# A change to a kernel

A Trainium2 kernel in raw Bass. Each change is traced through the code before it is run; then its result is given, and at the end why.

## The inputs

From the reference program:

~~~python
kernel_name = 'mk_flamingo_gated_d1_seqx_r4_84b567'
~~~

The reference program's inputs, by name, type and shape:

~~~text
x: float32 [32, 256, 256]
ctx_1024: float32 [32, 77, 256]
mask_BxS2_ik0: int32 [32, 77]
g_xattn: float32 [1]
g_ffn: float32 [1]
L0_xattn_Wq: float32 [256, 256]
L0_xattn_bq: float32 [256]
L0_xattn_Wk: float32 [256, 256]
L0_xattn_bk: float32 [256]
L0_xattn_Wv: float32 [256, 256]
L0_xattn_bv: float32 [256]
L0_xattn_Wfc: float32 [256, 256]
L0_xattn_bfc: float32 [256]
L0_ffn_gate_kernel: float32 [256, 8]
L0_ffn_w0_kernel: float32 [8, 256, 512]
L0_ffn_w1_kernel: float32 [8, 256, 512]
L0_ffn_wo_kernel: float32 [8, 512, 256]
~~~

## The kernel

This version passes the check below. Parts that the changes do not touch are left out, as marked.

~~~python
from contextlib import ExitStack
import concourse.bass as bass
from concourse import mybir
F32 = mybir.dt.float32
BF16 = mybir.dt.bfloat16
F32R = mybir.dt.float32r
I32 = mybir.dt.int32
U32 = mybir.dt.uint32
ALU = mybir.AluOpType
ACT = mybir.ActivationFunctionType
AX_X = mybir.AxisListType.X
P = 128
EPS = 1e-5
MASKED = -1e10
TOP_K = 2
ROW = 2
def flamingo_gated_layer(nc, x, ctx_in, mask, g_xattn, g_ffn, Wq, bq, Wk, bk, Wv, bv, Wfc, bfc,
                         gate_kernel, w0, w1, wo, out):
    B, S, D = x.shape
    K2 = ctx_in.shape[1]
    HD = 16
    H = D // HD
    QT = S // P
    NT = B * QT
    DC = D // P
    E, _, F = w0.shape
    FC = F // P
    scale = float(HD) ** -0.5
    assert QT == 2 and DC == 2 and B % 4 == 0
# ... lines 30 to 37 stand in the diff
    CH = -(-HK // P)
# ... lines 39 to 44 stand in the diff
    RW = D + ROW
    routed = nc.dram_tensor("routed_rows", [(E * REGION + SPARE) * P, RW], F32, kind="Internal").ap()
    x_t = x.rearrange("b (t p) d -> b p t d", p=P)
# ... lines 48 to 50 left out
    QW = 2 * F + FC // DC * D
    FR = QW // F
    assert FR == 3 and FC // DC * D == F and NQ == B // 2
    EARLY = 2 * DC
    split_w = nc.dram_tensor("split_weights", [NQ, P, 2 * QW], F32, kind="Internal").ap()
    with ExitStack() as ctx, ExitStack() as attention:
        memory = ctx
        def sb(name, shape, dt=F32):
            return memory.enter_context(nc.sbuf_tensor(name, shape, dt))
        def ps(name, shape, dt=F32):
            return ctx.enter_context(nc.psum_tensor(name, shape, dt))
        def sem(name):
            return ctx.enter_context(nc.semaphore(name))
        ident = sb("ident", [P, P])
# ... lines 65 to 69 left out
        eid = sb("eid", [P, 4], I32)
        ewt = sb("ewt", [P, 4])
# ... lines 72 to 78 stand in the diff
        gate_sb = sb("gate_sb", [P, DC, E])
        bias = sb("bias", [P, 3, DC])
        bfc_rows = sb("bfc_rows", [P, D])
        gates = sb("gates", [P, 2])
        tanhg = sb("tanhg", [P, 2])
# ... lines 84 to 94 stand in the diff
        head_lt = sb("head_lt", [P, CH, H])
        head_of = sb("head_of", [P, CH, 3])
        token_id = sb("token_id", [P, NT])
        token_i = sb("token_i", [P, NT], I32)
        expert_i = sb("expert_i", [P, 2, E], I32)
        expert_f = sb("expert_f", [P, 2, E])
        half_neg = sb("half_neg", [P, 2])
        neg_one = sb("neg_one", [P, 1])
        region0 = sb("region0", [P, E])
        pad_rows = sb("pad_rows", [P, RW])
        pad_i = sb("pad_i", [P, 1], I32)
        xb = sb("xb", [P, 2, QT, D])
        xg = sb("xg", [P, 2, QT, D])
        cb = sb("cb", [K2, 2, D])
        xn = sb("xn", [P, QT, D])
        xnT = sb("xnT", [P, DC, S])
# ... lines 111 to 122 stand in the diff
        mx = sb("mx", [P, 2, H])
        neg_mx = sb("neg_mx", [P, 2, H - S_FULL * HB])
        rden = sb("rden", [P, H])
        on = sb("on", [P, D])
# ... lines 127 to 153 left out
        base = sb("base", [P, E])
# ... lines 155 to 162 left out
        one_e = sb("one_e", [P, E])
        tend = sb("tend", [P, E])
        skip = sb("skip", [P, E])
        tile_i = sb("tile_i", [P, MOE_T], I32)
        tile_f = sb("tile_f", [P, MOE_T])
        past = sb("past", [P, MOE_T, E])
# ... lines 169 to 175 stand in the diff
        w_all = sb("w_all", [P, NQ, 2, FR, F], F32R)
        banks4 = ps("banks4", [P, 4, 512])
        psS, psK, psY = banks4[:, 0:3], banks4[:, 3], banks4[:, 3, D:2 * D]
        psT = ps("psT", [P, 512])
        psG = ps("psG", [P, 512])
        psA = ps("psA", [P, 512])
        psB = ps("psB", [P, 512])
        raw_in, const_in, mask_in, gates_in = sem("raw_in"), sem("const_in"), sem("mask_in"), sem("gates_in")
        raw_w, w_lo, w_hi, split_out, w_in = sem("raw_w"), sem("w_lo"), sem("w_hi"), sem("split_out"), sem("w_in")
        gate_in, x_in, ctx_in_s = sem("gate_in"), [sem("x_in0"), sem("x_in1")], [sem("ctx_in0"), sem("ctx_in1")]
        x1_out, pad_out, scattered = [sem("x1_out0"), sem("x1_out1")], sem("pad_out"), [sem(f"scattered{j}") for j in range(4)]
# ... lines 187 to 199 stand in the diff
        oT_ps, oT_sb, y_ps, x1_done = sem("oT_ps"), sem("oT_sb"), sem("y_ps"), sem("x1_done")
        stat2, mvar2, eps2, rstd2, xn2_done = sem("stat2"), sem("mvar2"), sem("eps2"), sem("rstd2"), sem("xn2_done")
        n2T_ps, n2T_sb, g_ps, r_ps = sem("n2T_ps"), sem("n2T_sb"), sem("g_ps"), sem("r_ps")
        l_cp, l_max, l_idx, l_idf, l_oh, l_any, gap_done = (
            sem(n) for n in ("l_cp", "l_max", "l_idx", "l_idf", "l_oh", "l_any", "gap_done"))
        egap_done, w_sum, w_rec, w_one, w_done = (sem(n) for n in ("egap_done", "w_sum", "w_rec", "w_one", "w_done"))
# ... lines 206 to 210 left out
        et_in, etT_ps, etT_hi, etT_lo, h0_ps, h1_ps = [sem("et_in0"), sem("et_in1")], sem("etT_ps"), sem("etT_hi"), sem("etT_lo"), sem("h0_ps"), sem("h1_ps")
        hs_done, hg_done, hgT_ps, hgT_hi, hgT_lo, ey_ps, ey_done, eid_done, added = (
            sem(n) for n in ("hs_done", "hg_done", "hgT_ps", "hgT_hi", "hgT_lo", "ey_ps", "ey_done", "eid_done", "added"))
        CONST_LOADS = 1 + 3 * 2
        N_IOTA = 8
# ... lines 216 to 229 stand in the diff
            for u in range(unroll):
                body(u, u, 0)
            with eng.Fori(1, turns) as it:
                for u in range(unroll):
                    body(it * unroll + u, u, it)
            for u in range(n - turns * unroll):
                body(turns * unroll + u, u, turns)
        def known(v, least):
            return not isinstance(v, int) or v >= least
        def below(v, end):
            return not isinstance(v, int) or v < end
        def after(eng, *waits):
            for done, v in waits:
                eng.wait_ge(done, v)
            if waits:
                eng.sem_inc(passed[eng.engine], 1)
        def pad_experts(eng, experts):
            eng.wait_ge(tab, 1)
            for e in experts:
                r = eng.value_load(base_i[0:1, e:e + 1], min_val=e * REGION * P, max_val=e * REGION * P + NT * P)
                eng.dma_start(routed[bass.ds(r, P), :], pad_rows[:]).then_inc(pad_out, 16)
# ... lines 251 to 271 stand in the diff
                    sp.dma_start(w_raw[:, n], rows_[bass.ds(q * P, P), :]).then_inc(raw_w, 16)
                rows_ = wo.rearrange("e k d -> (e k) d")
                src = rows_[bass.ds(q * 2 * P, 2 * P), :].rearrange("(o p) d -> p o d", o=2)
                sp.dma_start(w_raw[:, 2].rearrange("p (o d) -> p o d", o=2), src).then_inc(raw_w, 16)
            def store_piece(q):
                sp.wait_ge(w_lo, FR * (q + 1))
                dst = split_w[q] if isinstance(q, int) else split_w[bass.ds(q, 1)].rearrange("o p n -> p (o n)")
                sp.dma_start(dst, w_part[:].rearrange("p s r f -> p (s r f)").bitcast(F32)).then_inc(split_out, 16)
            def fetch_part(q, part):
                if q or part:
# ... lines 282 to 305 stand in the diff
                if early:
                    fetch_part(u * DC + 1, 0)
                    fetch_part(u * DC + 1, 1)
            batches(sp, batch)
# ... lines 310 to 324 left out
        def _(gp):
            gp.memset(ident[:], 0.0).then_inc(iota_done, 1)
            gp.wait_ge(iota_done, 1)
            gp.affine_select(out=ident[:], in_=ident[:], compare_op=ALU.not_equal, fill=1.0, base=0,
                             pattern=[[-1, P]], channel_multiplier=1).then_inc(ident_done, 1)
            gp.iota(head_i[:], [[P, CH], [-K2, H]], base=0, channel_multiplier=1).then_inc(iota_done, 1)
            gp.iota(own_i[:], [[-HD, HC]], base=0, channel_multiplier=1).then_inc(iota_done, 1)
            gp.iota(token_i[:], [[P, NT]], base=0, channel_multiplier=1).then_inc(iota_done, 1)
            gp.iota(expert_i[:], [[0, 2], [1, E]], base=0, channel_multiplier=0).then_inc(iota_done, 1)
            gp.iota(tile_i[:], [[1, MOE_T]], base=0, channel_multiplier=0).then_inc(iota_done, 1)
            gp.iota(pad_i[:], [[0, 1]], base=NT * P, channel_multiplier=1).then_inc(iota_done, 1)
            gp.memset(upper[:], 1.0).then_inc(iota_done, 1)
# ... lines 337 to 342 stand in the diff
                gp.tensor_scalar(neg1[:], mv1[:, :, 0], 0.0, -1.0, ALU.add, ALU.mult).then_inc(eps1, 1)
                if known(b, 1):
                    gp.wait_ge(xn_done, QT * b)
                gp.wait_ge(eps1, 2 * (b + 1))
# ... lines 347 to 370 stand in the diff
                gp.tensor_scalar(ve2[:], mv2[:, 1:2], EPS, 1.0, ALU.add, ALU.mult).then_inc(eps2, 1)
                gp.tensor_scalar(neg2[:], mv2[:, 0:1], 0.0, -1.0, ALU.add, ALU.mult).then_inc(eps2, 1)
# ... lines 373 to 390 left out
            def scatter(i, u4):
                after(gp, (slot_done, i + 1), (w_done, i + 1), (row_copy, i + 1), (row_id, i + 1))
                for k in range(TOP_K):
                    gp.indirect_dma_start(out=routed, out_offset=bass.IndirectOffsetOnAxis(ap=slot[:, u4, k:k + 1], axis=0),
                                          in_=rows[:, u4, k, :], in_offset=None).then_inc(scattered[u4], 16)
            def split_low(q, r):
# ... lines 397 to 416 stand in the diff
                        weigh(i - 3, (u4 - 3) % 4)
# ... lines 418 to 459 left out
        def _(act):
# ... lines 461 to 474 left out
            def ctx_evac(b):
                act.wait_ge(ctxT_ps, b + 1)
                if known(b, 1):
                    act.wait_ge(v_nat, b)
                act.copy(ctxT[:].rearrange("p c k -> p (c k)"), psK[:, 0:DC * K2]).then_inc(ctxT_sb, 1)
            def norm_1(b, u):
                act.wait_ge(rstd1, b + 1)
                if known(b, 1):
                    act.wait_ge(xT_ps, b)
                for t in range(QT):
                    act.activation(xn[:, t], xb[:, u, t], ACT.Identity, bias=shift1[:, t:t + 1], scale=rs1[:, t:t + 1]).then_inc(xn_done, 1)
# ... lines 486 to 495 stand in the diff
                if known(i, 1) and g == 0:
                    act.wait_ge(o_ps, i)
                act.copy(probT[:, c0:c1].rearrange("p c q -> p (c q)"), psT[:, 0:(c1 - c0) * P]).then_inc(t_sb, 1)
            def exp_scores(i, t):
                act.wait_ge(s_neg, i + 1)
                for j, h in enumerate(range(S_FULL * HB, H)):
                    act.activation(prob[:, t, h * K2:(h + 1) * K2], psS[:, S_FULL, j * K2:(j + 1) * K2], ACT.Exp,
                                   bias=neg_mx[:, t, j:j + 1], scale=scale).then_inc(s_heads, 1)
# ... lines 504 to 536 left out
            def v_first(b):
                act.wait_ge(v_nat, b + 1)
                act.copy(vparts[:, 0], psA[0:K2, 0:D]).then_inc(v_part, 1)
            norm_1(0, 0)
# ... lines 541 to 554 stand in the diff
                    t_evac(i, 1)
                    if known(i, 1):
# ... lines 557 to 567 stand in the diff
                        n2_evac(i - 2)
                    if t == 0 or more:
                        exp_scores(i + 1, 1 - t)
                    if known(i, 2):
                        copy_row(i - 2, (u4 - 2) % 4)
# ... lines 573 to 586 stand in the diff
            norm_2(NT - 2, 0, 2, LOOPS - 1)
# ... lines 588 to 627 left out
        @block.vector
# ... lines 629 to 639 stand in the diff
                    dve.wait_ge(rstd1, b)
                for t in range(QT):
                    dve.bn_stats(st1[:, t], xb[:, u, t]).then_inc(stat1, 1)
                after(dve, (stat1, QT * (b + 1)))
                for t in range(QT):
                    dve.bn_aggr(mv1[:, t], st1[:, t]).then_inc(mvar1, 1)
# ... lines 646 to 693 stand in the diff
            def k_split(b, part):
                dve.wait_ge(k_raw, DC * (b + 1))
                if part == 0:
                    dve.tensor_copy(kT2[:, 0], kT[:]).then_inc(k_hi, 1)
                else:
                    dve.wait_ge(k_hi, b + 1)
                    dve.tensor_tensor(kT2[:, 1], kT[:], kT2[:, 0].bitcast(F32), ALU.subtract).then_inc(k_sb, 1)
            def v_split(b, part):
                if part == 0:
                    dve.wait_ge(v_part, 3 * b + 1)
                    dve.tensor_tensor(vrest[:], psA[0:K2, 0:D], vparts[:, 0], ALU.subtract).then_inc(v_rest, 1)
                elif part == 1:
                    dve.wait_ge(v_rest, b + 1)
                    dve.tensor_copy(vparts[:, 1], vrest[:]).then_inc(v_part, 1)
                else:
                    dve.wait_ge(v_part, 3 * b + 2)
                    dve.tensor_tensor(vparts[:, 2], vrest[:], vparts[:, 1], ALU.subtract).then_inc(v_part, 1)
            def v_evac(b, u):
                dve.wait_ge(v_ps, b + 1)
                dve.tensor_tensor(vbd[:, u, :, :, 0:HD].rearrange("p c h d -> p (c h) d"),
                                  psA[:, 0:CH * 3 * HD].rearrange("p (n d) -> p n d", d=HD),
                                  head_of[:].rearrange("p c (h o) -> p (c h) o", o=1).to_broadcast([P, CH * 3, HD]), ALU.mult).then_inc(v_sb, 1)
            split = S_FULL * HB
            S_PARTS = [(psS[:, 0:S_FULL, 0:HB * K2].rearrange("p n (h k) -> p n h k", k=K2), 0, S_FULL, HB),
                       (psS[:, S_FULL:S_FULL + 1, 0:(H - split) * K2].rearrange("p n (h k) -> p n h k", k=K2), split, 1, H - split)]
            def s_largest(i, t, part):
                dve.wait_ge(s_ps, i + 1)
                sv, h0, n, k = S_PARTS[part]
# ... lines 722 to 770 left out
            def place(i, u4):
                dve.tensor_tensor(picked[:], chosen[:], pos[:].rearrange("p (o e) -> p o e", o=1).to_broadcast([P, TOP_K, E]), ALU.mult).then_inc(pick_done, 1)
                dve.wait_ge(pick_done, i + 1)
                dve.tensor_reduce(slotf[:], picked[:], AX_X, ALU.add).then_inc(slotf_done, 1)
                dve.wait_ge(slotf_done, i + 1)
                dve.tensor_copy(slot[:, u4], slotf[:]).then_inc(slot_done, 1)
                dve.wait_ge(base_done, i + 1)
# ... lines 778 to 833 stand in the diff
                        place(i - 3, (u4 - 3) % 4)
# ... lines 835 to 898 left out
        def _(pe):
            pe.wait_ge(ident_done, 2)
            pe.wait_ge(raw_in, 16 * 4)
            for n in range(4):
                for c in range(DC):
# ... lines 904 to 910 stand in the diff
                    pe.wait_ge(k_raw, DC * b)
                for c in range(DC):
                    m = pe.transpose(psK[:, c * K2:(c + 1) * K2], cb[:, u, c * P:(c + 1) * P], ident[0:K2, 0:K2])
                m.then_inc(ctxT_ps, 1)
            def keys(b):
                pe.wait_ge(ctxT_sb, b + 1)
                for a in range(2):
                    for c in range(DC):
                        m = pe.matmul(psK[:, a * K2:(a + 1) * K2], wT["wk"][:, c, a * P:(a + 1) * P], ctxT[:, c], start=(c == 0), stop=(c == DC - 1))
                m.then_inc(k_ps, 1)
            def x_T(b):
                pe.wait_ge(xn_done, QT * (b + 1))
                if known(b, 1):
                    pe.wait_ge(v_sb, b)
                for c in range(DC):
                    for t in range(QT):
                        m = pe.transpose(psA[:, c * S + t * P:c * S + (t + 1) * P], xn[:, t, c * P:(c + 1) * P], ident[:])
                m.then_inc(xT_ps, 1)
            def queries(b, a):
                pe.wait_ge(xT_sb, b + 1)
                for c in range(DC):
                    m = pe.matmul(psA[:, a * S:(a + 1) * S], wT["wq"][:, c, a * P:(a + 1) * P], xnT[:, c], start=(c == 0), stop=(c == DC - 1))
                if a == DC - 1:
                    m.then_inc(q_ps, 1)
            def values(b):
                pe.wait_ge(q_lo, DC * (b + 1))
                for c in range(DC):
                    m = pe.matmul(psA[0:K2, 0:D], ctxT[:, c], wT["wv"][:, c], start=(c == 0), stop=(c == DC - 1))
                m.then_inc(v_nat, 1)
            def flatten_values(b):
                pe.wait_ge(v_part, 3 * (b + 1))
                for j in range(CH):
                    s = P * j % K2
                    h = first_head[j]
# ... lines 945 to 965 stand in the diff
                if g == 0:
# ... lines 967 to 1008 left out
            def rank(i):
                pe.wait_ge(l_any, i + 1)
                pe.matmul(psG[:, D + E:D + 2 * E], upper[:], chosen_any[:], start=True, stop=True)
                pe.matmul(psG[:, D + 2 * E:D + 3 * E], ones[:], chosen_any[:], start=True, stop=True).then_inc(r_ps, 1)
            pe.wait_ge(wT_sb, 4)
            ctx_T(0, 0, 0)
            x_T(0)
            keys(0)
# ... lines 1017 to 1077 stand in the diff
            project(NT - 1)
            n2_T(NT - 2, 2)
# ... lines 1080 to 1093 left out
            def weight(e, c, part, run, first=0, n=F):
                at = ((c * 2 + part) * FR + run) * F + first
# ... lines 1096 to 1157 left out
def kernel(**inputs):
# ... lines 1159 to 1168 left out
    B, S, D = inputs["x"].shape
# ... lines 1170 to 1173 left out
~~~

## The check

Each version is built for the chip and then run in the instruction-level simulator with its race detector on. The run must end, and the outputs must be finite and agree with the reference within bounds. A version can fail by a data race, a semaphore race, a deadlock, NaN or inf, wrong values, a read of memory that it has not written, or a refusal by the build. The simulator fills memory that was never written with NaN and refuses most reads of bytes that still belong to an earlier tile. The race detector takes semaphore waits and drains, with what follows from them, as order. Queue order serves between TensorE's matmuls and transposes, except in the row-tile case below; on another engine it does not order a compute instruction's write after an earlier compute instruction's read, whatever the distance. It also counts as data races, when nothing orders them, two engines on one PSUM bank and 32-partition quadrant, reads included; two matmuls from different row tiles of one tiling mode into one bank and quadrant; and two Pool instructions in which different Q7 cores both read or both write the same 16 partitions, the cores being counted from each operand's start partition. A wait on an engine's compute instruction covers its earlier compute instructions. Most reads of SBUF or PSUM bytes last written under another tensor's name are refused, padding included.

## Change 1, to the kernel above

~~~diff
--- before.py
+++ after.py
@@ -30,8 +30,6 @@
     HB = 512 // K2
     HC = P // HD
     S_BANKS = [(n, h, min(HB, H - h)) for n, h in enumerate(range(0, H, HB))]
-    S_PIECES = [(n, c, max(h, c * HC), min(h + k, (c + 1) * HC)) for n, h, k in S_BANKS for c in range(DC)
-                if max(h, c * HC) < min(h + k, (c + 1) * HC)]
     S_FULL = H // HB
     assert len(S_BANKS) == 3 and S_FULL == 2
     HK = H * K2
@@ -39,6 +37,13 @@
     first_head = [min(P * c // K2, H - 3) for c in range(CH)]
     VW = HD + 1
     T_GROUPS = [(0, 4), (4, 8), (8, CH)]
+    PR = 2 * HD
+    NP = H // 2
+    PC = P // PR
+    MASK_ROW = 3 * PR
+    STACK = MASK_ROW + 1
+    STACKED = ((0, 0), (0, 1), (1, 0))
+    assert HB % 2 == 0 and PC * DC == NP and STACK <= P
     REGION = NT + 1
     MOE_T = NT * TOP_K + E - 1
     SPARE = MOE_T - NT * TOP_K
@@ -72,7 +77,9 @@
         etT = sb("etT", [P, 2, 2, DC, P], F32R)
         hgT = sb("hgT", [P, 2, FC, P], F32R)
         memory = attention
-        sb("early_weights", [P, EARLY * 2 * QW])
+        early_w = sb("early_weights", [P, EARLY * 2 * QW])
+        raw = early_w[:, 0:4 * DC * D].rearrange("p (n c d) -> p n c d", n=4, c=DC)
+        masked = early_w[0:1, 4 * DC * D:4 * DC * D + B * K2]
         w_raw = sb("w_raw", [P, FR, F])
         w_part = sb("w_part", [P, 2, FR, F], F32R)
         wT = {n: sb(f"{n}T", [P, DC, D]) for n in ("wk", "wq", "wv", "wfc")}
@@ -84,11 +91,11 @@
         upper = sb("upper", [P, P], BF16)
         ones = sb("ones", [P, P], BF16)
         valid = sb("valid", [P, B * K2], BF16)
-        masked = sb("masked", [P, B * K2], BF16)
         own_i = sb("own_i", [P, HC], I32)
         own_f = sb("own_f", [P, HC])
         own_lt = sb("own_lt", [P, HC])
         own = sb("own", [P, HC])
+        own2 = sb("own2", [P, 2])
         pick_key = sb("pick_key", [K2, 3 * K2], BF16)
         head_i = sb("head_i", [P, CH, H], I32)
         head_f = sb("head_f", [P, CH, H])
@@ -111,12 +118,12 @@
         ctxT = sb("ctxT", [P, DC, K2])
         vparts = sb("vparts", [K2, 3, D], BF16)
         vrest = sb("vrest", [K2, D])
-        qT = sb("qT", [P, 2, 2, DC, S], F32R)
+        qT = sb("qT", [P, 2, DC, S], F32R)
+        q_stack = sb("q_stack", [P, 2, NP, S], F32R)
         kT = sb("kT", [P, DC, K2])
         kT2 = sb("kT2", [P, 2, DC, K2], F32R)
-        kbd = sb("kbd", [P, 2, 2, DC, HC, K2], F32R)
-        share = sb("share", [P, P], BF16)
-        mrow = sb("mrow", [P, 2, K2], BF16)
+        kbd = sb("kbd", [P, 2, DC, 2, K2], F32R)
+        k_stack = sb("k_stack", [P, 2, NP, 2, K2], F32R)
         vbd = sb("vbd", [P, 2, CH, 3, VW])
         prob = sb("prob", [P, 2, CH * P])
         probT = sb("probT", [P, CH, P])
@@ -169,7 +176,6 @@
         texp = sb("texp", [P, MOE_T])
         texp2 = sb("texp2", [P, MOE_T])
         tblk = sb("tblk", [P, MOE_T])
-        raw = sb("raw", [P, 4, DC, D])
         mask_sb = prob[:].rearrange("p t n -> p (t n)").bitcast(I32)[:, 0:B * K2]
         attention.close()
         memory = ctx
@@ -187,13 +193,15 @@
         iota_done, ident_done, dv_const = sem("iota_done"), sem("ident_done"), sem("dv_const")
         wT_ps, wT_sb, tanh_done, valid_done = sem("wT_ps"), sem("wT_sb"), sem("tanh_done"), sem("valid_done")
         stat1, mvar1, eps1, rstd1, xn_done = sem("stat1"), sem("mvar1"), sem("eps1"), sem("rstd1"), sem("xn_done")
-        xg_done, kbd_done, mrow_done = sem("xg_done"), sem("kbd_done"), sem("mrow_done")
+        xg_done, kbd_done = sem("xg_done"), sem("kbd_done")
         ctxT_ps, ctxT_sb, xT_ps, xT_sb = sem("ctxT_ps"), sem("ctxT_sb"), sem("xT_ps"), sem("xT_sb")
         k_ps, k_sb, q_ps, q_sb, v_ps, v_sb = (sem(n) for n in ("k_ps", "k_sb", "q_ps", "q_sb", "v_ps", "v_sb"))
         q_lo, k_raw, k_hi = sem("q_lo"), sem("k_raw"), sem("k_hi")
         half_done = sem("half_done")
         neg1_done, neg2_done = sem("neg1_done"), sem("neg2_done")
         v_nat, v_part, v_rest = sem("v_nat"), sem("v_part"), sem("v_rest")
+        xr_in = [sem("xr_in0"), sem("xr_in1")]
+        q_in, k_in, ones_done = [sem("q_in0"), sem("q_in1")], [sem("k_in0"), sem("k_in1")], sem("ones_done")
         s_ps, s_max, s_sub, p_done = sem("s_ps"), sem("s_max"), sem("s_sub"), sem("p_done")
         s_neg, s_heads = sem("s_neg"), sem("s_heads")
         t_ps, t_sb, o_ps, o_rec, o_sb = sem("t_ps"), sem("t_sb"), sem("o_ps"), sem("o_rec"), sem("o_sb")
@@ -216,14 +224,16 @@
         UNR = 2
         LOOPS = B // UNR
         PEELED = 2
+        Q_LANDED = 16 * len(STACKED) * PC
+        K_LANDED = 16 * (len(STACKED) * PC + 1)
         def batches(eng, body):
             for b in range(PEELED * UNR):
                 body(b, b % UNR, b // UNR)
-            with eng.Fori(PEELED, LOOPS - 1) as it:
+            with eng.Fori(PEELED, LOOPS - PEELED) as it:
                 for u in range(UNR):
                     body(it * UNR + u, u, it)
-            for u in range(UNR):
-                body(B - UNR + u, u, LOOPS - 1)
+            for b in range(B - PEELED * UNR, B):
+                body(b, b % UNR, b // UNR)
         def tiles(eng, body, n=MOE_T, unroll=4):
             turns = n // unroll
             assert n - turns * unroll >= 2
@@ -251,21 +261,52 @@
         block = ctx.enter_context(nc.Block())
         @block.sync
         def _(sp):
-            def load_batch(b, u):
-                sp.dma_start(xb[:, u], x_t[b] if isinstance(b, int) else x_t[bass.ds(b, 1)].rearrange("o p t d -> p (o t) d")).then_inc(x_in[u], 16)
-                sp.dma_start(cb[:, u], ctx_in[b] if isinstance(b, int) else ctx_in[bass.ds(b, 1)].rearrange("o k d -> k (o d)")).then_inc(ctx_in_s[u], 16)
-            sp.dma_start(xb[:, 0], x_t[0]).then_inc(x_in[0], 16)
-            sp.dma_start(cb[:, 0], ctx_in[0]).then_inc(ctx_in_s[0], 16)
+            def rows_of(src, b, pattern):
+                return src[b] if isinstance(b, int) else src[bass.ds(b, 1)].rearrange(pattern)
+            def load_x(b, u):
+                sp.dma_start(xb[:, u], rows_of(x_t, b, "o p t d -> p (o t) d")).then_inc(x_in[u], 16)
+            def load_ctx(b, u):
+                sp.dma_start(cb[:, u], rows_of(ctx_in, b, "o k d -> k (o d)")).then_inc(ctx_in_s[u], 16)
+            def load_residual(b, u):
+                if known(b, 2):
+                    after(sp, (x1_done, QT * (b - 1)))
+                sp.dma_start(xg[:, u], rows_of(x_t, b, "o p t d -> p (o t) d")).then_inc(xr_in[u], 16)
+            def stack_keys(b, u):
+                after(sp, (kbd_done, 2 * (b + 1)), *([(s_ps, QT * (b - 1))] if known(b, 2) else []))
+                for r, (_, part) in enumerate(STACKED):
+                    for j in range(PC):
+                        sp.dma_start(k_stack[r * PR:(r + 1) * PR, u, j::PC].rearrange("p c s k -> p c (s k)").bitcast(F32),
+                                     kbd[j * PR:(j + 1) * PR, part].rearrange("p c s k -> p c (s k)").bitcast(F32)).then_inc(k_in[u], 16)
+                sp.dma_start(k_stack[MASK_ROW:STACK, u].rearrange("p n s k -> p (n s) k").bitcast(F32),
+                             masked[:, bass.ds(b * K2, K2)].rearrange("p (o k) -> p o k", o=1).to_broadcast([1, H, K2])).then_inc(k_in[u], 16)
+            def stack_queries(b, u):
+                for done, want in ((q_sb, 0), (q_lo, 1)):
+                    after(sp, (done, DC * (b + 1)), *([(s_ps, QT * (b - 1))] if known(b, 2) else []))
+                    for r, (part, _) in enumerate(STACKED):
+                        if part == want:
+                            for j in range(PC):
+                                sp.dma_start(q_stack[r * PR:(r + 1) * PR, u, j::PC].bitcast(F32), qT[j * PR:(j + 1) * PR, part].bitcast(F32)).then_inc(q_in[u], 16)
+            load_x(0, 0)
+            load_ctx(0, 0)
             for n, w in enumerate((Wk, Wq, Wv, Wfc)):
                 sp.dma_start(raw[:, n], w.rearrange("(c p) d -> p c d", p=P)).then_inc(raw_in, 16)
-            load_batch(1, 1)
+            load_x(1, 1)
+            load_ctx(1, 1)
             sp.dma_start(gate_sb[:], gate_kernel.rearrange("(c p) e -> p c e", p=P)).then_inc(gate_in, 16)
-            sp.wait_ge(dv_const, 1)
-            sp.dma_start(out[NT * P:NT * P + P, :], pad_rows[:, 0:D]).then_inc(pad_out, 16)
+            load_residual(0, 0)
+            after(sp, (xn_done, QT))
+            load_x(2, 0)
+            after(sp, (ctxT_ps, 1))
+            load_ctx(2, 0)
             sp.wait_ge(dv_const, 2)
-            for s in range(SPARE):
-                t0 = (E * REGION + s) * P
-                sp.dma_start(routed[t0:t0 + P, :], pad_rows[:]).then_inc(pad_out, 16)
+            stack_keys(0, 0)
+            stack_queries(0, 0)
+            after(sp, (xn_done, QT * 2))
+            load_x(3, 1)
+            after(sp, (ctxT_ps, 2))
+            load_ctx(3, 1)
+            stack_keys(1, 1)
+            stack_queries(1, 1)
             def load_piece(q):
                 for n, w in enumerate((w0, w1)):
                     rows_ = w.rearrange("e k f -> (e k) f")
@@ -282,24 +323,35 @@
                     sp.wait_ge(w_in, 16 * (2 * q + part))
                 sp.dma_start(w_all[:, q, part].rearrange("p r f -> p (r f)").bitcast(F32), split_w[q][:, part * QW:(part + 1) * QW]).then_inc(w_in, 16)
             load_piece(0)
+            sp.dma_start(out[NT * P:NT * P + P, :], pad_rows[:, 0:D]).then_inc(pad_out, 16)
+            for s in range(SPARE):
+                t0 = (E * REGION + s) * P
+                sp.dma_start(routed[t0:t0 + P, :], pad_rows[:]).then_inc(pad_out, 16)
             def store_x1(i, slot_):
                 sp.wait_ge(x1_done, i + 1)
                 dst = out[i * P:(i + 1) * P, :] if isinstance(i, int) else out[bass.ds(i * P, P), :]
                 sp.dma_start(dst, x1[:, slot_]).then_inc(x1_out[slot_], 16)
             def batch(b, u, n):
-                if below(b, B - 2):
-                    after(sp, (xn_done, QT * (b + 1)))
-                    after(sp, (xg_done, QT * (b + 1)))
-                    after(sp, (ctxT_ps, b + 1))
-                    load_batch(b + 2, u)
+                more, more2, more4 = below(b, B - 1), below(b, B - 2), below(b, B - 4)
+                if more4:
+                    after(sp, (xn_done, QT * (b + 3)))
+                    load_x(b + 4, u)
+                    after(sp, (ctxT_ps, b + 3))
+                    load_ctx(b + 4, u)
+                if more2:
+                    stack_keys(b + 2, u)
+                    stack_queries(b + 2, u)
                 if u == 0 and known(n, 1):
                     store_piece(n - 1)
                     load_piece(n)
                 early = not below(b, B - UNR)
                 if known(b, 1):
                     store_x1(b * QT - 1, 1)
+                if more:
+                    load_residual(b + 1, 1 - u)
                 if early:
                     sp.wait_ge(split_out, 16 * (LOOPS - 1))
+                    sp.wait_ge(k_in[1], K_LANDED * LOOPS)
                     fetch_part(u * DC, 0)
                     fetch_part(u * DC, 1)
                 store_x1(b * QT, 0)
@@ -337,6 +389,7 @@
             gp.wait_ge(iota_done, N_IOTA)
             gp.affine_select(out=upper[:], in_=upper[:], compare_op=ALU.is_gt, fill=0.0, base=0,
                              pattern=[[1, P]], channel_multiplier=-1).then_inc(ident_done, 1)
+            gp.memset(q_stack[MASK_ROW:STACK].bitcast(F32), 1.0).then_inc(ones_done, 1)
             def rstd_1(b):
                 after(gp, (mvar1, QT * (b + 1)))
                 gp.tensor_scalar(ve1[:], mv1[:, :, 1], EPS, 1.0, ALU.add, ALU.mult).then_inc(eps1, 1)
@@ -347,24 +400,22 @@
                 gp.tensor_tensor(rs1[:], ve1[:], half_neg[:], ALU.pow).then_inc(neg1_done, 1)
                 gp.wait_ge(neg1_done, b + 1)
                 gp.tensor_tensor(shift1[:], neg1[:], rs1[:], ALU.mult).then_inc(rstd1, 1)
-            def spread_keys(b, u):
-                after(gp, *([(s_ps, QT * (b - 1))] if known(b, 2) else []))
-                gp.tensor_copy(mrow[:, u], masked[:, bass.ds(b * K2, K2)]).then_inc(mrow_done, 1)
-                gp.wait_ge(k_sb, b + 1)
-                for a, c in ((a, c) for a in range(2) for c in range(DC)):
-                    gp.tensor_tensor(kbd[:, u, a, c], kT2[:, a, c].bitcast(F32).rearrange("p (o k) -> p o k", o=1).to_broadcast([P, HC, K2]),
-                                     own[:].rearrange("p (h o) -> p h o", o=1).to_broadcast([P, HC, K2]), ALU.mult).then_inc(kbd_done, 1)
+            def spread_keys(b, landed):
+                after(gp, (k_sb, b + 1), *landed)
+                for a in range(2):
+                    gp.tensor_tensor(kbd[:, a], kT2[:, a].bitcast(F32).rearrange("p c (o k) -> p c o k", o=1).to_broadcast([P, DC, 2, K2]),
+                                     own2[:].rearrange("p (o s l) -> p o s l", o=1, l=1).to_broadcast([P, DC, 2, K2]), ALU.mult).then_inc(kbd_done, 1)
             def residual(b, u, n):
-                gp.wait_ge(x_in[u], 16 * (n + 1))
-                if known(b, 2):
-                    gp.wait_ge(x1_done, QT * (b - 1))
+                gp.wait_ge(xr_in[u], 16 * (n + 1))
                 for t in range(QT):
-                    gp.tensor_tensor(xg[:, u, t], xb[:, u, t], bfc_rows[:], ALU.add).then_inc(xg_done, 1)
+                    gp.tensor_tensor(xg[:, u, t], xg[:, u, t], bfc_rows[:], ALU.add).then_inc(xg_done, 1)
             gp.wait_ge(half_done, 1)
             rstd_1(0)
             rstd_1(1)
             gp.wait_ge(dv_const, 2)
-            spread_keys(0, 0)
+            spread_keys(0, [])
+            rstd_1(2)
+            spread_keys(1, [(k_in[0], K_LANDED)])
             residual(0, 0, 0)
             def rstd_2(i):
                 after(gp, (mvar2, i + 1))
@@ -397,20 +448,20 @@
                 after(gp, (w_hi, FR * q + r + 1))
                 gp.tensor_tensor(w_part[:, 1, r], w_raw[:, r], w_part[:, 0, r].bitcast(F32), ALU.subtract).then_inc(w_lo, 1)
             def batch(b, u, n):
-                more, more2 = below(b, B - 1), below(b, B - 2)
+                more, more2, more3 = below(b, B - 1), below(b, B - 2), below(b, B - 3)
                 for t in range(QT):
                     i = b * QT + t
                     u4 = u * QT + t
-                    if t == 0 and more:
-                        spread_keys(b + 1, 1 - u)
+                    if t == 0 and more2:
+                        spread_keys(b + 2, [(k_in[1 - u], K_LANDED * (n + u + 1))])
                     if known(i, 4):
                         scatter(i - 4, u4)
                     if t == 0 and known(i, 1):
                         rstd_2(i - 1)
                     if t == 1 and more:
                         residual(b + 1, 1 - u, n + u)
-                    if t == 0 and more2:
-                        rstd_1(b + 2)
+                    if t == 0 and more3:
+                        rstd_1(b + 3)
                     if known(i, 2):
                         number_rows(i - 2, (u4 - 2) % 4)
                     if known(i, 3):
@@ -486,10 +537,12 @@
             def x_evac(b):
                 act.wait_ge(xT_ps, b + 1)
                 act.copy(xnT[:].rearrange("p c s -> p (c s)"), psA[:]).then_inc(xT_sb, 1)
-            def q_evac(b, u):
+            def q_evac(b, landed):
                 act.wait_ge(q_ps, b + 1)
+                for done, v in landed:
+                    act.wait_ge(done, v)
                 for a in range(DC):
-                    act.activation(qT[:, u, 0, a], psA[:, a * S:(a + 1) * S], ACT.Identity, bias=bias[:, 0, a:a + 1]).then_inc(q_sb, 1)
+                    act.activation(qT[:, 0, a], psA[:, a * S:(a + 1) * S], ACT.Identity, bias=bias[:, 0, a:a + 1]).then_inc(q_sb, 1)
             def t_evac(i, g):
                 c0, c1 = T_GROUPS[g]
                 act.wait_ge(t_ps, 3 * i + g + 1)
@@ -541,14 +594,19 @@
             ctx_evac(0)
             x_evac(0)
             norm_1(1, 1)
-            q_evac(0, 0)
+            q_evac(0, [])
             v_first(0)
             ctx_evac(1)
+            x_evac(1)
+            norm_1(2, 0)
+            q_evac(1, [(q_in[0], Q_LANDED)])
             exp_scores(0, 0)
-            x_evac(1)
+            v_first(1)
+            ctx_evac(2)
             t_evac(0, 0)
+            x_evac(2)
             def batch(b, u, n):
-                more, more2 = below(b, B - 1), below(b, B - 2)
+                more, more2, more3 = below(b, B - 1), below(b, B - 2), below(b, B - 3)
                 for t in range(QT):
                     i = b * QT + t
                     u4 = u * QT + t
@@ -557,11 +615,11 @@
                         o_evac(i - 1)
                     if known(i, 2):
                         norm_2(i - 2, t, (u4 - 2) % 4, n if u4 >= 2 else n - 1)
-                    if t == 0 and more:
-                        q_evac(b + 1, 1 - u)
+                    if t == 0 and more2:
+                        q_evac(b + 2, [(q_in[1 - u], Q_LANDED * (n + u + 1))])
                     t_evac(i, 2)
-                    if t == 1 and more2:
-                        norm_1(b + 2, u)
+                    if t == 1 and more3:
+                        norm_1(b + 3, 1 - u)
                     if known(i, 3):
                         exp_gap(i - 3)
                     if known(i, 2):
@@ -573,14 +631,14 @@
                         l_evac(i - 2)
                     if u4 >= 4 - FR:
                         split_high(n, u4 - (4 - FR))
-                    if t == 1 and more2:
-                        x_evac(b + 2)
-                    if t == 0 and more:
-                        v_first(b + 1)
+                    if t == 1 and more3:
+                        x_evac(b + 3)
+                    if t == 0 and more2:
+                        v_first(b + 2)
                     if t == 0 or more:
                         t_evac(i + 1, 0)
-                    if t == 0 and more2:
-                        ctx_evac(b + 2)
+                    if t == 0 and more3:
+                        ctx_evac(b + 3)
             batches(act, batch)
             o_evac(NT - 1)
             exp_gap(NT - 3)
@@ -629,11 +687,14 @@
         def _(dve):
             dve.memset(half_neg[:], -0.5).then_inc(half_done, 1)
             dve.memset(pad_rows[:, 0:D], 0.0).then_inc(dv_const, 1)
-            dve.memset(pad_rows[:, D + 1:D + 2], 0.0).then_inc(valid_done, 1)
-            dve.memset(neg_one[:], -1.0).then_inc(valid_done, 1)
-            dve.memset(ones[:], 1.0).then_inc(valid_done, 1)
-            dve.memset(share[:], 1.0 / P).then_inc(valid_done, 1)
-            dve.memset(one_e[:], 1.0).then_inc(valid_done, 1)
+            made = [0]
+            def const(m):
+                m.then_inc(valid_done, 1)
+                made[0] += 1
+            const(dve.memset(pad_rows[:, D + 1:D + 2], 0.0))
+            const(dve.memset(neg_one[:], -1.0))
+            const(dve.memset(ones[:], 1.0))
+            const(dve.memset(one_e[:], 1.0))
             def stats_1(b, u, n):
                 dve.wait_ge(x_in[u], 16 * (n + 1))
                 if known(b, 1):
@@ -646,48 +707,49 @@
             stats_1(0, 0, 0)
             stats_1(1, 1, 0)
             dve.wait_ge(iota_done, N_IOTA)
-            dve.tensor_copy(pad_rows[:, D:D + 1], pad_i[:]).then_inc(valid_done, 1)
-            dve.tensor_copy(token_id[:], token_i[:]).then_inc(valid_done, 1)
-            dve.tensor_copy(expert_f[:], expert_i[:]).then_inc(valid_done, 1)
-            dve.tensor_copy(tile_f[:], tile_i[:]).then_inc(valid_done, 1)
-            dve.tensor_copy(head_f[:], head_i[:]).then_inc(valid_done, 1)
-            dve.tensor_copy(own_f[:], own_i[:]).then_inc(valid_done, 1)
-            dve.wait_ge(valid_done, 11)
-            dve.tensor_scalar(head_lt[:], head_f[:], K2 - 0.5, None, ALU.is_lt).then_inc(valid_done, 1)
-            dve.tensor_scalar(own_lt[:], own_f[:], HD - 0.5, None, ALU.is_lt).then_inc(valid_done, 1)
-            dve.tensor_scalar(region0[:], expert_f[:, 0], float(REGION * P), None, ALU.mult).then_inc(valid_done, 1)
-            dve.tensor_scalar(base[:], expert_f[:, 0], float(REGION * P), None, ALU.mult).then_inc(valid_done, 1)
-            dve.wait_ge(valid_done, 15)
-            dve.scalar_tensor_tensor(out=own[:], in0=own_f[:], scalar=-0.5, in1=own_lt[:], op0=ALU.is_gt, op1=ALU.mult).then_inc(valid_done, 1)
-            dve.scalar_tensor_tensor(out=head_f[:], in0=head_f[:], scalar=-0.5, in1=head_lt[:], op0=ALU.is_gt, op1=ALU.mult).then_inc(valid_done, 1)
-            dve.wait_ge(valid_done, 17)
+            const(dve.tensor_copy(pad_rows[:, D:D + 1], pad_i[:]))
+            const(dve.tensor_copy(token_id[:], token_i[:]))
+            const(dve.tensor_copy(expert_f[:], expert_i[:]))
+            const(dve.tensor_copy(tile_f[:], tile_i[:]))
+            const(dve.tensor_copy(head_f[:], head_i[:]))
+            const(dve.tensor_copy(own_f[:], own_i[:]))
+            dve.wait_ge(valid_done, made[0])
+            const(dve.tensor_scalar(head_lt[:], head_f[:], K2 - 0.5, None, ALU.is_lt))
+            const(dve.tensor_scalar(own_lt[:], own_f[:], HD - 0.5, None, ALU.is_lt))
+            const(dve.tensor_scalar(region0[:], expert_f[:, 0], float(REGION * P), None, ALU.mult))
+            const(dve.tensor_scalar(base[:], expert_f[:, 0], float(REGION * P), None, ALU.mult))
+            dve.wait_ge(valid_done, made[0])
+            const(dve.scalar_tensor_tensor(out=own[:], in0=own_f[:], scalar=-0.5, in1=own_lt[:], op0=ALU.is_gt, op1=ALU.mult))
+            const(dve.scalar_tensor_tensor(out=head_f[:], in0=head_f[:], scalar=-0.5, in1=head_lt[:], op0=ALU.is_gt, op1=ALU.mult))
+            dve.wait_ge(valid_done, made[0])
+            const(dve.tensor_reduce(own2[:], own[:].rearrange("p (j s) -> p s j", s=2), AX_X, ALU.add))
             for c in range(CH):
-                dve.tensor_copy(head_of[:, c], head_f[:, c, first_head[c]:first_head[c] + 3]).then_inc(valid_done, 1)
-            dve.wait_ge(valid_done, 17 + CH)
+                const(dve.tensor_copy(head_of[:, c], head_f[:, c, first_head[c]:first_head[c] + 3]))
+            dve.wait_ge(valid_done, made[0])
             for u in range(2):
-                dve.tensor_copy(vbd[:, u, :, :, HD], head_of[:]).then_inc(valid_done, 1)
+                const(dve.tensor_copy(vbd[:, u, :, :, HD], head_of[:]))
             dve.wait_ge(mask_in, 16)
-            dve.tensor_scalar(valid[:], mask_sb, 0, None, ALU.not_equal).then_inc(valid_done, 1)
-            dve.tensor_scalar(masked[:], mask_sb, 0, MASKED / scale, ALU.is_equal, ALU.mult).then_inc(valid_done, 1)
+            const(dve.tensor_scalar(valid[:], mask_sb, 0, None, ALU.not_equal))
+            const(dve.tensor_scalar(masked, mask_sb[0:1], 0, MASKED / scale, ALU.is_equal, ALU.mult))
             dve.wait_ge(const_in, 16 * CONST_LOADS)
             dve.wait_ge(tanh_done, 1)
-            dve.tensor_scalar(bfc_rows[:], bfc_rows[:], tanhg[:, 0:1], None, ALU.mult).then_inc(valid_done, 1)
-            dve.wait_ge(valid_done, 22 + CH)
-            dve.memset(prob[:, :, HK:CH * P], 0.0).then_inc(valid_done, 1)
+            const(dve.tensor_scalar(bfc_rows[:], bfc_rows[:], tanhg[:, 0:1], None, ALU.mult))
+            dve.wait_ge(valid_done, made[0])
+            const(dve.memset(prob[:, :, HK:CH * P], 0.0))
             dve.wait_ge(ident_done, 2)
-            dve.tensor_copy(pick_key[:].rearrange("p (o k) -> p o k", o=3), ident[0:K2, 0:K2].rearrange("p (o k) -> p o k", o=1).to_broadcast([K2, 3, K2])).then_inc(valid_done, 1)
-            dve.wait_ge(valid_done, 24 + CH)
+            const(dve.tensor_copy(pick_key[:].rearrange("p (o k) -> p o k", o=3), ident[0:K2, 0:K2].rearrange("p (o k) -> p o k", o=1).to_broadcast([K2, 3, K2])))
+            dve.wait_ge(valid_done, made[0])
             dve.engine_nop().then_inc(dv_const, 1)
             def biased_low(dst, ps_part, bias_part, high):
                 return dve.scalar_tensor_tensor(out=dst, in0=ps_part, scalar=bias_part, in1=high.bitcast(F32), op0=ALU.add, op1=ALU.subtract)
-            def q_low(b, u):
+            def q_low(b):
                 dve.wait_ge(q_sb, DC * (b + 1))
                 for a in range(DC):
-                    biased_low(qT[:, u, 1, a], psA[:, a * S:(a + 1) * S], bias[:, 0, a:a + 1], qT[:, u, 0, a]).then_inc(q_lo, 1)
+                    biased_low(qT[:, 1, a], psA[:, a * S:(a + 1) * S], bias[:, 0, a:a + 1], qT[:, 0, a]).then_inc(q_lo, 1)
             def k_evac(b):
                 dve.wait_ge(k_ps, b + 1)
                 if known(b, 1):
-                    dve.wait_ge(kbd_done, 2 * DC * b)
+                    dve.wait_ge(kbd_done, 2 * b)
                 for a in range(DC):
                     dve.scalar_tensor_tensor(out=kT[:, a], in0=psK[:, a * K2:(a + 1) * K2], scalar=bias[:, 1, a:a + 1],
                                              in1=valid[:, bass.ds(b * K2, K2)], op0=ALU.add, op1=ALU.mult).then_inc(k_raw, 1)
@@ -778,56 +840,62 @@
             k_evac(0)
             k_split(0, 0)
             k_split(0, 1)
-            q_low(0, 0)
+            q_low(0)
             for part in range(3):
                 v_split(0, part)
             v_evac(0, 0)
+            k_evac(1)
+            k_split(1, 0)
+            k_split(1, 1)
+            stats_1(2, 0, 1)
+            q_low(1)
             for part in range(2):
                 s_largest(0, 0, part)
             s_negate(0, 0)
             s_shift(0, 0)
-            k_evac(1)
-            k_split(1, 0)
-            k_split(1, 1)
+            for part in range(3):
+                v_split(1, part)
+            v_evac(1, 1)
             def batch(b, u, n):
-                more, more2 = below(b, B - 1), below(b, B - 2)
+                more, more2, more3 = below(b, B - 1), below(b, B - 2), below(b, B - 3)
                 for t in range(QT):
                     i = b * QT + t
                     u4 = u * QT + t
-                    keys = t == 0 and known(b, 1) and more
+                    keys = t == 0 and more2
+                    vals = t == 1 and more2
                     softmax = t == 0 or more
                     placed = known(i, 3)
                     if keys:
-                        k_evac(b + 1)
-                    if t == 1 and more:
-                        v_split(b + 1, 0)
+                        k_evac(b + 2)
+                    if vals:
+                        v_split(b + 2, 0)
                     if softmax:
                         s_largest(i + 1, 1 - t, 0)
                     if keys:
-                        k_split(b + 1, 0)
+                        k_split(b + 2, 0)
                     if placed:
                         free_rows(i - 3, 0)
                     if softmax:
                         s_largest(i + 1, 1 - t, 1)
                     if keys:
-                        k_split(b + 1, 1)
+                        k_split(b + 2, 1)
                     if placed:
                         free_rows(i - 3, 1)
-                    if t == 1 and more:
-                        v_split(b + 1, 1)
+                    if vals:
+                        v_split(b + 2, 1)
                     if softmax:
                         s_negate(i + 1, 1 - t)
-                    if t == 1 and more:
-                        v_split(b + 1, 2)
+                    if vals:
+                        v_split(b + 2, 2)
                     if softmax:
                         s_shift(i + 1, 1 - t)
-                    if t == 0 and more:
-                        q_low(b + 1, 1 - u)
-                    if t == 0 and more2:
-                        stats_1(b + 2, u, n + 1)
+                    if keys:
+                        q_low(b + 2)
+                    if t == 0 and more3:
+                        stats_1(b + 3, 1 - u, n + u + 1)
                     o_norm(i)
-                    if t == 1 and more:
-                        v_evac(b + 1, 1 - u)
+                    if vals:
+                        v_evac(b + 2, u)
                     if known(i, 1):
                         residual_1(i - 1, u if t else 1 - u, 1 - t, b if t else b - 1)
                     if known(i, 3):
@@ -904,7 +972,7 @@
                     for o in range(DC):
                         m = pe.transpose(banks4[:, n, (c * DC + o) * P:(c * DC + o + 1) * P], raw[:, n, o, c * P:(c + 1) * P], ident[:])
                 m.then_inc(wT_ps, 1)
-            PARTS = ((0, 0), (0, 1), (1, 0))
+            PARTS = STACKED
             def ctx_T(b, u, n):
                 pe.wait_ge(ctx_in_s[u], 16 * (n + 1))
                 if known(b, 1):
@@ -945,21 +1013,16 @@
                     for n in range(3):
                         m = pe.matmul(psA[:, j * 3 * HD:(j + 1) * 3 * HD], pick_key[:, s:s + P], vparts[:, n, h * HD:(h + 3) * HD], start=(n == 0), stop=(n == 2))
                 m.then_inc(v_ps, 1)
-            def scores(i, u, t, b):
-                pe.wait_ge(q_lo, DC * (b + 1))
-                pe.wait_ge(kbd_done, 2 * DC * (b + 1))
-                pe.wait_ge(mrow_done, b + 1)
+            def scores(i, u, t, n):
+                pe.wait_ge(q_in[u], Q_LANDED * (n + 1))
+                pe.wait_ge(k_in[u], K_LANDED * (n + 1))
                 if known(i, 1):
                     pe.wait_ge(s_sub, i)
                     pe.wait_ge(s_heads, (H - S_FULL * HB) * i)
-                for n, h, k in S_BANKS:
-                    pe.matmul(psS[:, n, 0:k * K2], share[:], mrow[:, u].rearrange("p (o k) -> p o k", o=1).to_broadcast([P, k, K2]),
-                              start=True, stop=False, skip_group_check=True)
-                for (q_part, k_part), (n, c, h0, h1) in ((part, piece) for part in PARTS for piece in S_PIECES):
-                    first = S_BANKS[n][1]
-                    m = pe.matmul(psS[:, n, (h0 - first) * K2:(h1 - first) * K2], qT[:, u, q_part, c, t * P:(t + 1) * P],
-                                  kbd[:, u, k_part, c, h0 - c * HC:h1 - c * HC].rearrange("p h k -> p (h k)"),
-                                  start=False, stop=True, skip_group_check=True)
+                for j in range(NP):
+                    bank, at = 2 * j // HB, 2 * j % HB * K2
+                    m = pe.matmul(psS[:, bank, at:at + 2 * K2], q_stack[0:STACK, u, j, t * P:(t + 1) * P],
+                                  k_stack[0:STACK, u, j].rearrange("p s k -> p (s k)"), start=True, stop=True)
                 m.then_inc(s_ps, 1)
             def prob_T(i, t, g):
                 c0, c1 = T_GROUPS[g]
@@ -1017,61 +1080,67 @@
             queries(0, 0)
             queries(0, 1)
             values(0)
+            ctx_T(1, 1, 0)
             pe.wait_ge(dv_const, 2)
             pe.wait_ge(gate_in, 16)
+            pe.wait_ge(ones_done, 1)
             flatten_values(0)
-            ctx_T(1, 1, 0)
-            scores(0, 0, 0, 0)
             keys(1)
             x_T(1)
+            queries(1, 0)
+            queries(1, 1)
+            scores(0, 0, 0, 0)
+            values(1)
+            ctx_T(2, 0, 1)
+            flatten_values(1)
             prob_T(0, 0, 0)
+            keys(2)
+            x_T(2)
             scores(1, 0, 1, 0)
             def batch(b, u, n):
-                more, more2 = below(b, B - 1), below(b, B - 2)
+                more, more2, more3 = below(b, B - 1), below(b, B - 2), below(b, B - 3)
                 for t in range(QT):
                     i = b * QT + t
                     u4 = u * QT + t
                     prob_T(i, t, 1)
-                    if t == 0 and more:
-                        queries(b + 1, 0)
-                    if t == 0:
-                        if more:
-                            pe.wait_ge(k_raw, DC * (b + 2))
-                    elif more2:
-                        pe.wait_ge(ctxT_sb, b + 3)
+                    if t == 0 and more2:
+                        queries(b + 2, 0)
+                        pe.wait_ge(k_raw, DC * (b + 3))
+                    if t == 1 and more3:
+                        pe.wait_ge(ctxT_sb, b + 4)
                     if known(i, 1):
                         o_T(i - 1)
                     if known(i, 3):
                         rank(i - 3)
-                    if t == 0 and more:
-                        queries(b + 1, 1)
+                    if t == 0 and more2:
+                        queries(b + 2, 1)
                     attend(i, u, b, 0)
                     prob_T(i, t, 2)
                     attend(i, u, b, 1)
                     attend(i, u, b, 2)
                     if known(i, 2):
                         n2_T(i - 2, (u4 - 2) % 4)
-                    if t == 1 and more:
-                        flatten_values(b + 1)
+                    if t == 1 and more2:
+                        flatten_values(b + 2)
                     if known(i, 1):
                         project(i - 1)
                     if known(i, 2):
                         gate(i - 2)
-                    if t == 1 and more2:
-                        x_T(b + 2)
-                    if t == 0 and more:
-                        values(b + 1)
+                    if t == 1 and more3:
+                        x_T(b + 3)
+                    if t == 0 and more2:
+                        values(b + 2)
                     if t == 0 or more:
                         prob_T(i + 1, 1 - t, 0)
                     if more:
-                        scores(i + 2, 1 - u, t, b + 1)
-                    if more2:
+                        scores(i + 2, 1 - u, t, n + u)
+                    if more3:
                         if known(i, 1):
                             pe.wait_ge(x1_done, i)
                         if t == 0:
-                            ctx_T(b + 2, u, n + 1)
+                            ctx_T(b + 3, 1 - u, n + u + 1)
                         else:
-                            keys(b + 2)
+                            keys(b + 3)
             batches(pe, batch)
             o_T(NT - 1)
             rank(NT - 3)
~~~

### Trace

1. The diff, hunk by hunk.
- `S_PIECES` goes. New constants: PR=32, PC=4, MASK_ROW=96, STACK=97. With DC=2, D=256, so H=16 and NP=8.
- `raw` and a one-partition fp32 `masked` become views of `early_weights`; the old `masked` and `raw` tensors go; `own2` is new.
- `qT` and `kbd` lose their slot axis; `q_stack` and `k_stack` (both F32R, two slots) are new; `share` and `mrow` go.
- New semaphores `xr_in`, `q_in`, `k_in`, `ones_done`; Q_LANDED=16·12=192, K_LANDED=16·13=208.
- `batches` peels four batches at each end.
- SP: separate x, ctx and residual loads, `stack_keys`, `stack_queries`, pad stores moved, a new wait on `k_in[1]` before `fetch_part`.
- Pool: memset of `q_stack[96:97]`, `spread_keys` with `own2`, `residual` in place on `xg`, lookahead deepened by one.
- ACT, DVE: lookahead deepened, counted constants, `own2` reduce, `masked` write.
- PE: `scores` becomes eight matmuls of K=97; prologue and loop reordered.

2. `masked` inside `early_weights`. `raw` takes columns 0..2047 and `masked` starts at 2048. QW=3F with F=512 gives a row of 4·2·1536=12288 columns. EARLY=4 and the fetches `u*DC`, `u*DC+1` sit within NQ=B//2; 12288−2048 leaves 10240 columns for B·K2. HB=512//K2 with S_FULL=2 and three banks gives HB of 6 or 7, so K2≤85, and any B up to 120 fits. DVE writes `masked` before `dv_const` reaches 2, and SP has `sp.wait_ge(dv_const, 2)` ahead of `stack_keys(0, 0)`. Could `w_all` overwrite `raw` or `masked` early? The last reader of `masked` is `stack_keys(B-1, 1)`, and `sp.wait_ge(k_in[1], K_LANDED * LOOPS)` counts LOOPS odd batches. Slot 0's `stack_keys(B-2, 0)` is covered by another route: `store_x1(b*QT-1, 1)` waits only for tile 2B−5, but `stack_keys(B-1)` waited `kbd_done` 2B, and `spread_keys(B-1)` (b=B−3, u=1, n=LOOPS−2) waited `k_in[0] ≥ 208·LOOPS`. That chain closes it.

3. Layout. `own[p,h]` is 1 for p//16==h; `own2[p,s]` sums h≡s mod 2. Pair index j::PC selects pairs j and j+4 for c=0,1; chunk c rows 32j..32j+31 hold heads 8c+2j, 8c+2j+1, which is pair 4c+j. Matmul j writes heads 2j, 2j+1 at bank 2j//HB; HB is even by the assert, so 6, and banks are 0,0,0,1,1,1,2,2. Rows 0–95 give qhi·khi, qhi·klo, qlo·khi; row 96 gives 1·masked. Each matmul has `start=True, stop=True` on its own columns, and the Trainium skill, PSUM — Partial Sum Buffer, says such a start clears bits and leaves data. The values agree with the old form.

4. Reuse of `kbd` and `qT`. `spread_keys(b+2)` at b=0: waits `k_in[1] ≥ 208·1`, batch 1's stack. At b=1 (u=1, n=0): `k_in[0] ≥ 416`, batches 0 and 2, and batch 2 is the previous reader. `q_evac` has the same counts on `q_in`. `q_low(b)` writes `qT[:,1]` after `q_sb`, which follows that wait. Can two batches be in flight on one `k_in[u]`? `stack_keys(b+2,u)` waits `s_ps ≥ 2(b+1)`, after `scores` passed its `k_in[u]` wait; for b=0 that is `s_ps ≥ 2`. But `spread_keys(1)` waits `k_in[0] ≥ 208` on Pool; `stack_keys(2)` waits `kbd_done ≥ 6`, later than that Pool wait. ACT's wait on `q_in[0]` for `q_evac(1)` precedes `q_sb ≥ 6`. All waits are ordered before the next increments.

5. `vbd` slots. `v_evac(b+2, u)` at t=1 writes the slot that `attend(2b+1, u)` reads. On DVE it follows `o_norm(i)`, and `v_ps` comes from `flatten_values(b+2)`, issued after `attend(i,u,b,2)` on PE; a wait on that matmul covers earlier PE instructions. Closed by `dve.wait_ge(v_ps, b + 1)`.

6. `xb`, `cb`, `xg`. `load_x(2,0)` after `xn_done ≥ 2`; `bn_stats` reads precede `rstd1`, which precedes `norm_1`. `stats_1(b+3, 1-u, n+u+1)` at b=0 waits `x_in[1] ≥ 32`, load 3. `load_x(4,0)` after `xn_done ≥ 6`, norm of batch 2. `ctx_T(3,1,1)` waits 32 likewise. `load_residual(2,0)` waits `x1_done ≥ 2`; `residual(1,1,0)` waits `xr_in[1] ≥ 16`, issued in SP batch 0. In SP batch 0, `stack_queries(2)` needs `q_lo ≥ 6`, from DVE tile 0, which needs no residual; `residual_1(2)` comes later. No cycle here.

7. PSUM bank 3, holding `psK` and `psY`. Prologue: `ctx_T(1)` waits `k_raw ≥ 2`; `keys(1)` waits `ctxT_sb`. `ctx_evac(1)` waits `v_nat ≥ 1`. `ctx_T(2)` waits `k_raw ≥ 4`; `keys(2)` follows `ctx_evac(2)`. At tile 0 PE waits `k_raw ≥ 6` (k_evac(2)) before `project`; at t=1 `ctxT_sb ≥ b+4`. `ctx_T(3)` at i=0 has no `x1_done` wait and none is needed, as no `psY` exists yet. In the tail the last `keys(B-1)` is at b=B−4 and `k_evac(B-1)` at b=B−3, where `more2` holds. `k_evac` writes `kT` after `kbd_done ≥ 2b`, which follows `k_sb`. The bank is ordered throughout.

8. `psA`. `x_T(1)` waits `v_sb ≥ 1`, `values(1)` waits `q_lo ≥ 4`, `flatten_values(1)` waits `v_part ≥ 6`, `x_T(2)` waits `v_sb ≥ 2` and `xn_done ≥ 6`. `norm_1(2)` waits `xT_ps ≥ 2` and `rstd1 ≥ 3`; `rstd_1(2)` needs `stats_1(2)`, placed before `q_low(1)` on DVE. DVE reaches it after `k_evac(1)`, which waits `kbd_done ≥ 2` from `spread_keys(0)`, ahead of `rstd_1(2)` on Pool. The prologue proceeds.

9. The removed reliance on `q_lo` in `scores` is replaced by `q_in`, which follows `q_sb` and `q_lo`. The moved pad store had `dv_const ≥ 1`; it now follows `dv_const ≥ 2`. `prob` aliases `mask_sb`; `exp_scores(0,0)` follows `s_ps`, after PE's `dv_const` wait.

10. Operand legality. The Trainium skill, DMA: Bandwidth & Descriptors, says a float32r destination always casts and needs GpSimd; every stacking DMA on SP uses `.bitcast(F32)` on both sides, as `fetch_part` does for `w_all`, so these are plain copies. The memset of `q_stack[96:97]` starts at partition 96, and PE waits `ones_done`. The broadcast source `to_broadcast([1, H, K2])` is allowed as a source repeat. SBUF-side patterns take partitions from dim 0 only. Whether a memset or DMA under an F32 view may feed an F32R matmul, the Trainium skill does not say; the bytes are written under the same tensor names that are read.

11. Pool pair rule. The memset at partition 96 writes from an operand start of 96, so core 0 by count; the only other writers of `q_stack` are DMAs on partitions 0–95. No second Pool access to those bytes exists.

12. Space. `q_stack` adds 16 KiB·2 slots=2·8·256·4=16384 bytes total, `qT` halves (−4096), `raw` goes (−8192), `kbd` shrinks by more than `k_stack` adds. Net growth is small or negative.

13. Forecast. No fault is certain from the printed lines; the bodies of `attend`, `o_norm` and the tail are left out. The riskiest new access is SP's write into `k_stack`/`q_stack` slot u while PE reads it, closed by `(s_ps, QT * (b - 1))`, and the reuse of `masked` by `w_all`, closed by `sp.wait_ge(k_in[1], K_LANDED * LOOPS)`. The version should pass; a residual risk lies in a build refusal over the F32R views or an unseen race.

Verdict before the run: it passes the check (chance of passing: 62 in 100).

### Result

The version failed with a data race.

~~~text
RaceCondition: Serialization hazard (Pool instruction with Q7 core 6 writing SBUF partitions 96-111 then Pool instruction with Q7 core 0 writing SBUF partitions 96-111): the earlier instruction is Pool instruction #15 and engine Pool is only synchronized with Pool instructions through #14 when the current instruction issues; two Q7 cores both reading, or both writing, the same 16 SBUF partitions at the same time can corrupt data and hang the Pool engine (seen on trn2 hardware). Make the Pool engine wait for the earlier instruction's completion before it issues the current one.
Earlier instruction:
I-814 :  PL TensorScalarAffineSelect wait:S[iota_done]>=8 out=[dt.bfloat16@upper_set:[[128, 128], [1, 128]]] in=[R[Pool_zero], dt.bfloat16@upper_set:[[128, 128], [1, 128]]] base=0 pattern=[[1, 128]] channel_multiplier=-1 compare_op=AluOpType.is_gt fill_value=nan  update:S[ident_done]++1
Current instruction:
I-815 :  PL Memset out=[dt.float32@q_stack_set+393216:[[4096, 1], [1, 4096]]] mode=Const constant=1065353216  update:S[ones_done]++1
~~~

## Trying a fix

The message pairs Pool instruction #15, the `affine_select` on `upper`, with the new memset of `q_stack[MASK_ROW:STACK]`. The cores are counted from each operand's start partition. `upper` starts at 0, so core 6 writes partitions 96-111; the memset starts at 96, so core 0 serves them. Pool is synchronized only through #14, as nothing waits for the second `ident_done` increment. The added memset line set this off. Step 11 looked only for accesses to the same bytes, but the rule concerns partitions. The same slip stands behind the memset: `rstd_1(0)` writes `ve1` from partition 0, again core 6, with no wait for `ones_done`. A repair can supply completion waits on both sides. The memset keeps its place, since every other printed Pool operand starts at partition 0.

~~~diff
--- before.py
+++ after.py
@@ -390,5 +390,7 @@
             gp.affine_select(out=upper[:], in_=upper[:], compare_op=ALU.is_gt, fill=0.0, base=0,
                              pattern=[[1, P]], channel_multiplier=-1).then_inc(ident_done, 1)
+            gp.wait_ge(ident_done, 2)
             gp.memset(q_stack[MASK_ROW:STACK].bitcast(F32), 1.0).then_inc(ones_done, 1)
+            gp.wait_ge(ones_done, 1)
             def rstd_1(b):
                 after(gp, (mvar1, QT * (b + 1)))
~~~

The two `affine_select` instructions bring `ident_done` to 2, and a wait on the second covers all earlier Pool work. The memset alone brings `ones_done` to 1, before `rstd_1(0)` issues. Both increments come from earlier Pool instructions that need nothing later, so no deadlock arises and no space is added. The remaining risk is a second fault in the deeper lookahead or in the stacking DMAs, which this early stop would have hidden. Chance of passing: 72 in 100.

The patched version passed the check.

The run confirms the two waits together, neither tested alone nor on a chip. They cure the fault and keep the whole change; Pool gives up only the overlap of the memset with its two neighbours. No other printed place needs mending. One clause of the cause is false: "nothing waits for the second `ident_done` increment". PE has `pe.wait_ge(ident_done, 2)` and DVE `dve.wait_ge(ident_done, 2)`; Pool had no such wait.

## Why change 1 failed

The rule that decides the case comes from the check: two Pool instructions race, when nothing orders them, if different Q7 cores both read or both write the same 16 partitions, whatever the tensors. Before the change, the printed Pool instructions around this place started at partition 0, so each group of partitions kept its core. The Trainium skill, GPSIMD Engine Reference, confirms that consecutive Pool instructions are no barrier between cores. Whether the two cores meet on a chip depends on timing.

The trace in hindsight. Step 11 went wrong. It counted the core correctly ("so core 0 by count") and then closed with "No second Pool access to those bytes exists." The printed hunk shows the neighbour directly above the memset, a write over all 128 partitions. On the other side, before the first write of `rstd_1(0)`, Pool waits on `half_done` and `mvar1` only. Step 10 checked just PE's wait on `ones_done`, and step 13 carried the error into "No fault is certain", although the printed lines alone decide this race.

Step 12 misstates a factor: `q_stack` is 8 KiB per slot, not 16 KiB; its total of 16384 bytes per partition is right. Step 10 overstates that every stacking DMA has `.bitcast(F32)` on both sides: the mask-row DMA's source `masked` has none and, being fp32, needs none. The patched version passed with those DMAs and F32 views as they were, so the build refusal that step 13 feared did not come.

To carry over. When a change places Pool instructions whose operands start at different partitions near each other, count the cores from each operand's start and compare them by 16-partition group, not by tensor, with every Pool instruction before and after that no completion wait separates. Where the cores differ and both read or both write, Pool must wait for the earlier instruction's completion before it issues the later one.
